# A change to a kernel

A Trainium2 kernel in raw Bass. Each change is traced through the code before it is run; then its result is given, and at the end why.

## The inputs

From the reference program:

~~~python
kernel_name = 'mk_perceiver_d1_seqx_r2_0635d6'
~~~

The reference program's inputs, by name, type and shape:

~~~text
x: float32 [32, 32, 1024]
ctx_512: float32 [32, 257, 256]
L0_xattn_Wq: float32 [1024, 1024]
L0_xattn_Wkv_expand: float32 [2048, 256]
L0_xattn_Wout: float32 [1024, 1024]
L0_attn_nu_log: float32 [128]
L0_attn_theta_log: float32 [128]
L0_attn_B_re: float32 [128, 1024]
L0_attn_B_im: float32 [128, 1024]
L0_attn_C_re: float32 [1024, 128]
L0_attn_C_im: float32 [1024, 128]
L0_attn_D: float32 [1024]
L0_ffn_in_gamma: float32 [1024]
L0_ffn_in_beta: float32 [1024]
L0_ffn_agg_w: float32 [1024, 1024]
L0_ffn_agg_b: float32 [1024]
L0_ffn_pn_gamma: float32 [1024]
L0_ffn_pn_beta: float32 [1024]
L0_ffn_d1_w: float32 [1024, 4096]
L0_ffn_d1_b: float32 [4096]
L0_ffn_d2_w: float32 [4096, 1024]
L0_ffn_d2_b: float32 [1024]
L0_ffn_bc_w: float32 [1024, 1024]
L0_ffn_bc_b: float32 [1024]
L0_ffn_gate_w: float32 [1024, 1024]
L0_ffn_gate_b: float32 [1024]
L0_ffn_out_gamma: float32 [1024]
L0_ffn_out_beta: float32 [1024]
~~~

## The kernel

This version passes the check below. Parts that the changes do not touch are left out, as marked.

~~~python
from contextlib import ExitStack
import concourse.bass as bass
from concourse import mybir
F32 = mybir.dt.float32
I32 = mybir.dt.int32
ALU = mybir.AluOpType
ACT = mybir.ActivationFunctionType
AX = mybir.AxisListType
P = 128
BANK = 512
TWO_PI = 6.283185307179586
MASKED = -1.0e38
LN_EPS = 1e-5
FFN_EPS = 1e-6
class Count:
    def __init__(self, sem):
        self.sem, self.n, self.term = sem, 0, 0
    def one(self, instruction, by=1):
        instruction.then_inc(self.sem, by)
        self.n += by
        return self.term + self.n
    def enter(self, turn, per_turn):
        self.start, self.per_turn, self.term = self.n, per_turn, turn * per_turn
    def leave(self, turns):
        assert self.n - self.start == self.per_turn, (self.n - self.start, self.per_turn)
        self.n, self.term = self.start + turns * self.per_turn, 0
def build(nc, x, ctx_512, Wq, Wkv, Wout, nu_log, theta_log, B_re, B_im, C_re, C_im, Dskip,
          in_gamma, in_beta, agg_w, agg_b, pn_gamma, pn_beta, d1_w, d1_b, d2_w, d2_b,
          bc_w, bc_b, gate_w, gate_b, out_gamma, out_beta, out):
    NB, SQ, D = x.shape
    L = ctx_512.shape[2]
    HEADS = 16
    HD = D // HEADS
    KD, KL = D // P, L // P
    BT = P // SQ
    G = NB // BT
    NST = nu_log.shape[0]
    HID = d1_w.shape[1]
    NJ = 4
    W4 = D // NJ
    H4 = HID // NJ
    STEPS = 4
    assert SQ == 32 and P == NST and L == 2 * P and W4 == 256 and H4 == 2 * BANK
    x_t = x.rearrange("b s d -> (b s) d").rearrange("(g p) d -> g p d", p=P)
    out_t = out.rearrange("b s d -> (b s) d").rearrange("(g p) d -> g p d", p=P)
    wo_t = Wout.rearrange("(g p) d -> g p d", p=P)
    with ExitStack() as ctx:
        mem = ctx.enter_context(nc.sbuf_tensor("mem", [P, 53200], F32))
        ps = ctx.enter_context(nc.psum_tensor("ps", [P, 8 * BANK], F32))
        top = [0]
        def take(cols, at=None):
            lo = top[0] if at is None else at
            if at is None:
                top[0] += cols
            assert lo + cols <= 53200, lo + cols
            return mem[:, lo:lo + cols]
        def shaped(ap, **dims):
            return ap.rearrange("p (" + " ".join(dims) + ") -> p " + " ".join(dims), **dims)
        R_WQ = 0
        R_WKV = KD * D
        R_O = R_WKV + KL * 2 * D
        R_WO = R_O + G * D
        R_BC = R_WO + KD * D
        R_T = R_BC + 4 * D
        wqT = shaped(take(KD * D, R_WQ), k=KD, n=D)
        wkvT = shaped(take(KL * 2 * D, R_WKV), k=KL, n=2 * D)
        o_all = shaped(take(G * D, R_O), g=G, n=D)
        woT = shaped(take(KD * D, R_WO), k=KD, n=D)
        bT = shaped(take(2 * D, R_BC), c=2, k=KD, n=NST)
        cT = shaped(take(2 * D, R_BC + 2 * D), c=2, n=D)
        gw = shaped(take(KD * D, R_WO), k=KD, n=D)
        raw = [take(D, R_T + i * D) for i in range(4)]
        qT = shaped(take(D, R_T + 4 * D), c=KD, t=P)
        kT = shaped(take(D, R_T + 5 * D), c=KD, t=P)
        v = take(D, R_T + 6 * D)
        ctx_in = take(L, R_T + 7 * D)
        ctxT = shaped(take(L, R_T + 7 * D + L), k=KL, t=P)
        raw_bc = take(4 * P, R_T + 7 * D + 2 * L)
        top[0] = R_T + 8 * D
        R_U = top[0]
        x_in = take(D)
        xn = take(D)
        xnT = shaped(take(D), k=KD, t=P)
        raw_wo = take(D)
        scores = shaped(take(HEADS * SQ), h=HEADS, k=SQ)
        probs = take(HEADS * SQ)
        probsT = shaped(take(HEADS * P), h=HEADS, q=P)
        o_st = take(D, R_T)
        oT = shaped(take(D, R_T + D), k=KD, t=P)
        xd = take(D, R_U + D)
        x2 = take(D, R_U + 2 * D)
        xd_last = take(D, R_U + 3 * D)
        x1 = take(D, R_U + 4 * D)
        x1n = take(D, R_U + 5 * D)
        x1nT = shaped(take(D, R_U + 6 * D), k=KD, t=P)
        top[0] = R_U + 7 * D
        R_STATE = top[0]
        state = [shaped(take(2 * BT * 48), c=2, b=BT, t=48) for _ in range(2)]
        stmp = shaped(take(2 * P), c=2, b=BT, t=SQ)
        R_H = top[0]
        hT = shaped(take(2 * P), c=2, b=BT, t=SQ)
        R_SKIP = top[0]
        dskip = take(D)
        zst = take(D, R_U)
        zT = shaped(take(D, R_U + D), k=KD, t=P)
        hid = take(H4, R_T)
        hidT = shaped(take(H4, R_T + D), c=H4 // P, m=P)
        th = take(W4, R_U + 4 * D)
        thb = take(W4, R_U + 4 * D + W4)
        tn = take(W4, R_U + 4 * D + 2 * W4)
        bcast = shaped(take(D, R_U + 5 * D), j=NJ, n=W4)
        gate_out = take(D, R_U + 5 * D)
        gate_bias = take(D, R_U + 6 * D)
        d1_bias = take(H4, R_SKIP)
        spread = shaped(take(G * P, R_STATE), g=G, t=P)
        tT = shaped(take(2 * P, R_H), c=2, m=P)
        back = shaped(take(G * 2 * D, R_WQ), t=G, w=2 * D)
        x_back, gate_back = back[:, :, 0:D], back[:, :, D:2 * D]
        t_z = [take(D, R_WO + i * D) for i in range(6)] + [take(D, R_O + (4 + i) * D) for i in range(2)]
        t_gamma = take(D, R_WO + 6 * D)
        t_beta = take(D, R_WO + 7 * D)
        packed_names = ["in_g", "in_b", "agg_b", "pn_g", "pn_b", "d2_b", "bc_b"]
        packed = {n: take(W4) for n in packed_names}
        ident = take(P)
        same_row = take(P)
        causal = take(SQ)
        group_mask = take(NJ)
        small = take(176)
        mvz = shaped(take(2 * G), g=G, c=2)
        zscale = take(G)
        zshift = take(G)
        SLOT = 2 * D
        ring = [take(SLOT, R_T + (1 + i) * SLOT) for i in range(3)] + [take(SLOT, R_WKV + SLOT)]
        resident = [take(SLOT, R_WQ + i * SLOT) for i in range(4)] + [take(SLOT, R_WKV), take(SLOT, R_U + 2 * D)] \
            + [take(SLOT, R_O + i * SLOT) for i in range(4)] + [take(SLOT, R_BC + i * SLOT) for i in range(2)]
        RING, RES = len(ring), len(resident)
        EARLY = 5
        D1P = 2 * KD
        D2P = HID // P // 2
        PIECES = D1P + D2P
# ... lines 141 to 154 left out
        s6f = small[:, 101:107]
        s24 = shaped(small[:, 107:131], j=NJ, c=6)
        ssmk = small[:, 131:133]
        powers8 = small[:, 133:141]
# ... lines 159 to 163 left out
        x2_d = nc.dram_tensor("x2_spill", [G, P, D], F32, kind="Internal").ap()
        gate_d = nc.dram_tensor("gate_spill", [G, P, D], F32, kind="Internal").ap()
        def bank(i, cols=BANK):
            return ps[:, i * BANK:i * BANK + cols]
        TA, TB = bank(0), bank(1)
        def sem(name):
            return ctx.enter_context(nc.semaphore(name))
# ... lines 171 to 176 left out
        dve_chain = sem("dve_chain")
        act_chain = sem("act_chain")
        pool_chain = sem("pool_chain")
        raw_in = [sem(f"raw_in{i}") for i in range(4)]
        x_loaded = sem("x_loaded")
        ctx_loaded = sem("ctx_loaded")
        wo_loaded = sem("wo_loaded")
# ... lines 184 to 186 left out
        b_full, b_free = sem("b_full"), sem("b_free")
# ... lines 188 to 196 left out
        pT_ready = sem("pT_ready")
        ost_ready = sem("ost_ready")
        y_full, y_read = sem("y_full"), sem("y_read")
        x1_ready = sem("x1_ready")
        x1n_ready = sem("x1n_ready")
        xd_ready = sem("xd_ready")
        bu_full, bu_evac = sem("bu_full"), sem("bu_evac")
        h_ready = sem("h_ready")
        c_full, c_read = sem("c_full"), sem("c_read")
        par_loaded = sem("par_loaded")
        gbias_loaded = sem("gbias_loaded")
# ... lines 208 to 210 left out
        res_in = sem("res_in")
        zv_ready, zr_ready = sem("zv_ready"), sem("zr_ready")
        st_in, st_full = sem("st_in"), sem("st_full")
        tn_ready = sem("tn_ready")
# ... lines 215 to 217 left out
        hsum_ready, hid_ready = sem("hsum_ready"), sem("hid_ready")
        g_full, g_read = sem("g_full"), sem("g_read")
        sig_ready = sem("sig_ready")
        x2_stored = sem("x2_stored")
        res_late = sem("res_late")
        th_loaded, zx_loaded = sem("th_loaded"), sem("zx_loaded")
        gate_stored = sem("gate_stored")
        back_in = [sem(f"back_in{i}") for i in range(2)]
        norm_arg, normed, scaled, skip_ready = sem("norm_arg"), sem("normed"), sem("scaled"), sem("skip_ready")
        bc_ready = sem("bc_ready")
        tail_in = sem("tail_in")
        bb_full, bb_read = sem("bb_full"), sem("bb_read")
        tz_ready = sem("tz_ready")
        fin_ready = sem("fin_ready")
        xd_half, bzero, tsum_ready = sem("xd_half"), sem("bzero"), sem("tsum_ready")
        zshift_ready, tz_used = sem("zshift_ready"), sem("tz_used")
        passed_dve, passed_pool, passed_pe = sem("passed_dve"), sem("passed_pool"), sem("passed_pe")
        out_done = sem("out_done")
        z_added, centred = sem("z_added"), sem("centred")
        block = ctx.enter_context(nc.Block())
        NA0 = NB0 = KD + 4
        PER_TILE = 3
        NB1 = NB0 + PER_TILE * G
        N_RING = PIECES - RES
        RESIDENT_Q = [1, 4, 7, 10, 12, 15, 18, 20, 23, 26, 28, 31]
        BC_DONE = 2 * (KD // 2) + STEPS * N_RING
        NB2 = NB1 + 2 * G
        AGG = KD // 2
        chunk_of = [(j, c) for j in range(NJ) for c in range(2)]
        def piece_source(q):
            if q < D1P:
                i, k = divmod(q, KD)
                return d1_w[k * P:(k + 1) * P, :].rearrange("p (j n) -> p j n", j=NJ)[:, :, i * BANK:(i + 1) * BANK]
            c, jp = divmod(q - D1P, 2)
            return d2_w.rearrange("(j c p) n -> p c j n", j=NJ, c=H4 // P)[:, c, 2 * jp:2 * jp + 2, :]
        def as_piece(slot, q):
            return shaped(slot, j=NJ, n=BANK) if q < D1P else shaped(slot, j=2, n=D)
        @block.sync
        def _(sp):
            def load_ctx(g):
                for j in range(BT):
                    sp.dma_start(ctx_in[32 * j:32 * j + SQ, :], ctx_512[g * BT + j, 0:SQ, :])\
                      .then_inc(ctx_loaded, 16)
            def load_prep(g):
                sp.dma_start(raw_wo, wo_t[g, :, :]).then_inc(wo_loaded, 16)
                for n, w in enumerate((C_re, C_im)):
                    sp.dma_start(raw_bc[:, n * P:(n + 1) * P], w[bass.ts(g, P), :]).then_inc(bc_loaded, 16)
                for n, w in enumerate((B_re, B_im)):
                    sp.dma_start(raw_bc[:, (2 + n) * P:(3 + n) * P], w[:, bass.ts(g, P)])\
                      .then_inc(bc_loaded, 16)
            sp.dma_start(x_in, x_t[0, :, :]).then_inc(x_loaded, 16)
            for n in range(KD + 4):
                s = n % 4
# ... lines 271 to 278 left out
                      .then_inc(raw_in[s], 16)
                if n == 3:
                    load_ctx(0)
            load_prep(0)
            sp.wait_ge(xn_ready, 1)
            sp.dma_start(x_in, x_t[1, :, :]).then_inc(x_loaded, 16)
            sp.dma_start(dskip, Dskip[None, :].broadcast_to([P, D])).then_inc(dskip_loaded, 16)
            def next_tile(it):
                sp.wait_ge(a_free, NA0 + PER_TILE * it + PER_TILE)
                sp.wait_ge(b_free, NB0 + PER_TILE * it + PER_TILE)
                load_ctx(it + 1)
                load_prep(it + 1)
                sp.wait_ge(xn_ready, it + 2)
            with sp.Fori(0, G - 2) as it:
                next_tile(it)
                sp.dma_start(x_in, x_t[it + 2, :, :]).then_inc(x_loaded, 16)
            next_tile(G - 2)
            sp.dma_start(x_in, x_t[0, :, :]).then_inc(x_loaded, 16)
            for name, w in (("in_g", in_gamma), ("in_b", in_beta), ("agg_b", agg_b), ("pn_g", pn_gamma),
                            ("pn_b", pn_beta), ("d2_b", d2_b), ("bc_b", bc_b)):
                for j in range(NJ):
                    sp.dma_start(packed[name][32 * j:32 * j + 32, :],
                                 w[None, j * W4:(j + 1) * W4].broadcast_to([32, W4])).then_inc(par_loaded, 16)
            bc_v = bc_w.rearrange("(n j p) d -> n p j d", j=2, p=P)
            def store_x2(g):
                sp.wait_ge(c_read, 2 * g + 3)
                sp.dma_start(x2_d[g, :, :], x2).then_inc(x2_stored, 16)
            sp.wait_ge(y_read, 2)
            sp.dma_start(x_in, x_t[1, :, :]).then_inc(x_loaded, 16)
            with sp.Fori(2, G) as g:
                sp.wait_ge(y_read, 2 * g)
                sp.dma_start(x_in, x_t[g, :, :]).then_inc(x_loaded, 16)
                store_x2(g - 2)
            store_x2(G - 2)
            sp.wait_ge(ost_ready, G)
            def load_resident(r):
                sp.dma_start(as_piece(resident[r], RESIDENT_Q[r]), piece_source(RESIDENT_Q[r])).then_inc(res_late, 16)
            load_resident(EARLY + 1)
            load_resident(EARLY + 2)
            sp.wait_ge(y_full, 2 * G)
            sp.dma_start(gw, gate_w.rearrange("(k p) n -> p k n", p=P)).then_inc(gw_loaded, 16)
            load_resident(EARLY + 3)
            store_x2(G - 1)
            load_resident(EARLY + 4)
            sp.wait_ge(x2_stored, 16 * G)
            last = x2_d.rearrange("g (b s) d -> (g b) s d", s=SQ)
            for j in range(NJ):
                sp.dma_start(th[32 * j:32 * j + 32, :], last[:, SQ - 1, j * W4:(j + 1) * W4])\
                  .then_inc(th_loaded, 16)
            sp.wait_ge(xd_ready, G)
            sp.dma_start(gate_bias, gate_b[None, :].broadcast_to([P, D])).then_inc(gbias_loaded, 16)
            for j in range(NJ):
                sp.dma_start(d1_bias[32 * j:32 * j + 32, :],
                             d1_b[None, j * H4:(j + 1) * H4].broadcast_to([32, H4])).then_inc(gbias_loaded, 16)
            sp.wait_ge(zv_ready, 1)
            for r in (EARLY, RES - 2, RES - 1):
                load_resident(r)
            with sp.Fori(0, STEPS) as step:
                m = 0
                for q in range(PIECES):
                    if q in RESIDENT_Q:
                        continue
                    s = (AGG + m) % RING
                    sp.wait_ge(slot_used, N_RING * step + AGG + m - RING + 1)
                    sp.dma_start(as_piece(ring[s], q), piece_source(q)).then_inc(slot_in[s], 16)
                    m += 1
            for n in range(AGG):
                m = AGG + STEPS * N_RING + n
                sp.wait_ge(slot_used, m - RING + 1)
                sp.dma_start(shaped(ring[m % RING], j=2, n=D), bc_v[n, :, :, :]).then_inc(slot_in[m % RING], 16)
            sp.wait_ge(g_read, 2 * G + 2)
            sp.dma_start(t_gamma, out_gamma[None, :].broadcast_to([P, D])).then_inc(tail_in, 16)
            sp.dma_start(t_beta, out_beta[None, :].broadcast_to([P, D])).then_inc(tail_in, 16)
            sp.wait_ge(gate_stored, 16 * (G + 1))
# ... lines 353 to 365 left out
        def _(pool):
            chain = Count(pool_chain)
            def then(instruction):
                pool.wait_ge(pool_chain, chain.one(instruction))
            def ones_where_zero(ap, base, pattern):
                return nc.gpsimd.affine_select(out=ap, in_=ap, compare_op=ALU.not_equal, fill=1.0, base=base,
                                               pattern=pattern, channel_multiplier=1)
# ... lines 373 to 376 left out
            then(nc.gpsimd.memset(half, 0.5))
            quad = shaped(probsT[:, 0, :], j=BT, k=SQ)
            then(nc.gpsimd.memset(quad, 0.0))
            then(nc.gpsimd.affine_select(out=quad, in_=quad, compare_op=ALU.is_ge, fill=MASKED, base=0,
                                         pattern=[[-SQ, BT], [-1, SQ]], channel_multiplier=1))
            for j in range(BT):
                then(nc.gpsimd.tensor_copy(causal[32 * j:32 * j + 32, :], quad[32 * j:32 * j + 32, j, :]))
            then(nc.gpsimd.memset(probsT, 0.0))
# ... lines 385 to 387 left out
            def power_of(dst, src, exponent):
                return nc.gpsimd.tensor_tensor(dst, src, exponent, ALU.pow)
            pool.wait_ge(var_ready, 1)
            power_of(rstd, veps, power).then_inc(rstd_ready, 1)
            pool.wait_ge(const_ready, 1)
            for j in range(NJ):
                then(nc.gpsimd.memset(group_mask[32 * j:32 * j + 32, j:j + 1], 1.0))
            then(nc.gpsimd.memset(same_row, 0.0))
            for m in range(1 - NJ, NJ - 1):
                then(ones_where_zero(same_row, 32 * m, [[-1, P]]))
            ones_where_zero(same_row, 32 * (NJ - 1), [[-1, P]]).then_inc(const_ready, 1)
            pool.wait_ge(ssm_pool, 1)
            power_of(gam, ssm[:, 12:13], half).then_inc(gam_ready, 1)
            with pool.Fori(1, G) as g:
                pool.wait_ge(var_ready, g + 1)
                power_of(rstd, veps, power).then_inc(rstd_ready, 1)
            def load_o(g):
                nc.gpsimd.tensor_copy(o_st, o_all[:, g, :]).then_inc(ost_ready, 1)
            def residual(g, xd=xd):
                pool.wait_ge(var_ready, G + g + 1)
                power_of(rstd, veps, power).then_inc(rstd_ready, 1)
                if xd is not xd_last:
                    pool.wait_ge(c_read, 2 * g + 1)
                pool.wait_ge(x1n_ready, g + 1)
                nc.gpsimd.tensor_tensor(xd, x1n, dskip, ALU.mult).then_inc(xd_half, 1)
                pool.wait_ge(xd_half, g + 1)
                nc.gpsimd.tensor_tensor(xd, xd, x1, ALU.add).then_inc(xd_ready, 1)
            pool.wait_ge(dskip_loaded, 16)
            pool.wait_ge(o_evac, 2)
# ... lines 417 to 425 left out
            residual(G - 1, xd_last)
            pool.wait_ge(zv_ready, 1)
            power_of(zscale, vz, powers8).then_inc(zr_ready, 1)
            pool.wait_ge(c_full, 2 * G)
# ... lines 430 to 442 left out
            def skipped(t):
                pool.wait_ge(tz_ready, t + 1)
                nc.gpsimd.tensor_tensor(x_back[:, t, :], x_back[:, t, :], t_beta, ALU.add).then_inc(skip_ready, 1)
# ... lines 446 to 456 left out
        def _(act):
            A = Count(a_free)
            qk, vv = Count(qk_evac), Count(v_evac)
            def copy(dst, src):
                return nc.scalar.activation(dst, src, ACT.Copy)
            def bank_a(dst, src=None):
                act.wait_ge(a_full, A.term + A.n + 1)
                A.one(copy(dst, shaped(TA, k=4, n=P) if src is None else src))
# ... lines 465 to 481 left out
            def transposed(g):
                bank_a(xnT[:, 0:4, :])
                bank_a(ctxT, shaped(TA[:, 0:L], k=KL, n=P))
            def projected(g):
                for dst in (qT, kT):
                    for f in range(2):
                        act.wait_ge(qk_full, qk.term + qk.n + 1)
                        qk.one(copy(dst[:, 4 * f:4 * f + 4, :], shaped(bank(2 + f), c=4, t=P)))
                    if dst is qT:
                        bank_a(woT[:, 4:8, bass.ts(g, P)])
                for n in range(2):
                    act.wait_ge(v_full, vv.term + vv.n + 1)
                    vv.one(copy(v[:, n * BANK:(n + 1) * BANK], bank(4 + n)))
            def exponentials(g):
                act.wait_ge(shifted_ready, g + 1)
                nc.scalar.activation(probs, scores.rearrange("p h k -> p (h k)"), ACT.Exp,
                                     scale=float(HD) ** -0.5).then_inc(exp_ready, 1)
# ... lines 499 to 504 left out
            transposed(1)
            with act.Fori(0, G - 2) as it:
                A.enter(it, PER_TILE), qk.enter(it, 4), vv.enter(it, 2)
                exponentials(it)
# ... lines 509 to 512 left out
            projected(G - 1)
            for r in range(EARLY):
                act.dma_start(as_piece(resident[r], RESIDENT_Q[r]), piece_source(RESIDENT_Q[r])).then_inc(res_in, 16)
            agg_v = agg_w.rearrange("(n j p) d -> n p j d", j=2, p=P)
            for m in (3, 0):
# ... lines 518 to 523 left out
            def bu(g):
                act.wait_ge(bu_full, g + 1)
                for c in range(2):
                    last = nc.scalar.activation(state[0][:, c, :, 16:16 + SQ],
                                                shaped(bank(6)[:, c * P:(c + 1) * P], b=BT, t=SQ),
                                                ACT.Copy, scale=gam)
                last.then_inc(bu_evac, 1)
            act.wait_ge(gam_ready, 1)
            act.sem_inc(bu_evac, 1)
            bank_a(oT[:, 0:4, :])
            with act.Fori(1, G - 1) as g:
                A.enter(g - 1, 2)
                bank_a(x1nT[:, 0:4, :])
# ... lines 537 to 544 left out
            def z_tile(dst, src, t):
                at = slice(t, t + 1) if isinstance(t, int) else bass.ds(t, 1)
                return nc.scalar.activation(dst, src, ACT.Identity, scale=zscale[:, at], bias=zshift[:, at])
            def z_load(t, transposed_before):
                act.wait_ge(b_full, transposed_before)
                act.dma_start(zst, x2_d[t, :, :]).then_inc(zx_loaded, 16)
            def z_norm(t):
                act.wait_ge(zx_loaded, 16 * t + 16)
                z_tile(zst, zst, t).then_inc(z_ready, 1)
            def gate_store(t):
                act.wait_ge(g_read, 2 * t + 4)
                act.dma_start(gate_d[t, :, :], gate_out).then_inc(gate_stored, 16)
            def before_hidden(step):
                bank_a(zT[:, 0:4, :])
                z_load(2 * step + 1, NB2 + 3 * step + 1)
                bank_a(tT, shaped(TA[:, 0:2 * P], c=2, m=P))
                z_norm(2 * step + 1)
                bank_a(zT[:, 0:4, :])
                gate_store(2 * step)
            def hidden(step, more):
                if more:
                    z_load(2 * step + 2, NB2 + 3 * step + 2)
                for i in range(2):
                    act.wait_ge(hsum_ready, 2 * step + i + 1)
                    part = hid[:, i * BANK:(i + 1) * BANK]
                    nc.scalar.activation(part, part, ACT.Gelu).then_inc(hid_ready, 1)
                bank_a(hidT[:, 0:4, :])
                if more:
                    z_norm(2 * step + 2)
                gate_store(2 * step + 1)
            act.wait_ge(x2_stored, 16 * G)
            z_load(0, NB2)
            act.wait_ge(zshift_ready, 1)
            z_norm(0)
            bank_a(tT, shaped(TA[:, 0:2 * P], c=2, m=P))
            before_hidden(0)
            with act.Fori(0, STEPS - 1) as step:
                A.enter(step, 4)
                hidden(step, True)
                before_hidden(step + 1)
                A.leave(STEPS - 1)
            hidden(STEPS - 1, False)
            bank_a(tT, shaped(TA[:, 0:2 * P], c=2, m=P))
            def sigmoid_and_z(t):
                act.wait_ge(back_in[t % 2], 32 * (t // 2 + 1))
                nc.scalar.activation(gate_back[:, t, :], gate_back[:, t, :], ACT.Sigmoid).then_inc(sig_ready, 1)
                z_tile(t_z[t], x_back[:, t, :], t).then_inc(tz_ready, 1)
            act.wait_ge(g_read, 2 * G + 2)
            for t in range(G):
                sigmoid_and_z(t)
        @block.vector
        def _(dve):
            chain = Count(dve_chain)
            B = Count(b_free)
            def then(instruction):
                dve.wait_ge(dve_chain, chain.one(instruction))
            def bank_b(dst, src=None):
                dve.wait_ge(b_full, B.term + B.n + 1)
                B.one(nc.vector.tensor_copy(dst, shaped(TB, k=4, n=P) if src is None else src))
            def settled():
                dve.sem_inc(passed_dve, 1)
            def moments(src, eps):
                for i in range(2):
                    ins = nc.vector.bn_stats(s6[:, i, :], src[:, i * BANK:(i + 1) * BANK])
                    chain.one(ins) if i == 0 else then(ins)
                settled()
                then(nc.vector.bn_aggr(mv, s6))
                nc.vector.tensor_scalar_add(veps, mv[:, 1:2], eps).then_inc(var_ready, 1)
            def norm(dst, src, n):
                dve.wait_ge(rstd_ready, n + 1)
                return nc.vector.tensor_scalar(dst, src, mv[:, 0:1], rstd, ALU.subtract, ALU.mult)
            def layer_norm(g):
                dve.wait_ge(x_loaded, 16 * g + 16)
                moments(x_in, LN_EPS)
                norm(xn, x_in, g).then_inc(xn_ready, 1)
            layer_norm(0)
            col = [ssm[:, i:i + 1] for i in range(20)]
# ... lines 622 to 666 left out
            def prepared_o(g):
                bank_b(woT[:, 0:4, bass.ts(g, P)])
            def prepared_bc(g):
                dve.wait_ge(b_full, B.term + B.n + 1)
                nc.vector.tensor_copy(cT[:, 0, bass.ts(g, P)], TB[:, 0:P])
                nc.vector.tensor_scalar_mul(cT[:, 1, bass.ts(g, P)], TB[:, P:2 * P], -1.0)
                B.one(nc.vector.tensor_copy(bT[:, :, g, :], shaped(TB[:, 2 * P:4 * P], c=2, n=P)))
            def softmax(g):
                dve.wait_ge(s_full, g + 1)
                mask = causal[:, None, :].broadcast_to([P, HEADS // 2, SQ])
                for e in range(2):
                    ins = tt(scores[:, e::2, :], shaped(bank(6 + e)[:, 0:BANK // 2], h=HEADS // 2, k=SQ), mask, ALU.add)
                    chain.one(ins) if e == 0 else ins.then_inc(s_read, 1)
                dve.wait_ge(s_read, g + 2)
                then(nc.vector.reduce_max(mx, scores, axis=AX.X))
                tt(scores, scores, mx[:, :, None].broadcast_to([P, HEADS, SQ]), ALU.subtract)\
                    .then_inc(shifted_ready, 1)
                dve.wait_ge(exp_ready, g + 1)
                then(nc.vector.reduce_sum(rs, shaped(probs, h=HEADS, k=SQ), axis=AX.X))
                then(nc.vector.reciprocal(ri, rs))
                for j in range(BT):
                    r = slice(32 * j, 32 * j + 32)
                    last = nc.vector.transpose(probsT[r, :, 32 * j:32 * j + SQ], probs[r, :])
                last.then_inc(pT_ready, 1)
            def attention_out(g):
                for n in range(2):
                    dve.wait_ge(o_full, 2 * g + n + 1)
                    tt(o_all[:, g, n * BANK:(n + 1) * BANK], bank(4 + n), ri[:, 8 * n:8 * n + 8, None].broadcast_to([P, 8, HD]), ALU.mult)\
                        .then_inc(o_evac, 1)
# ... lines 696 to 702 left out
            dve.sem_inc(s_read, 1)
            def attend(it, more):
                bank_b(xnT[:, 4:8, :])
                softmax(it)
                prepared_o(it + 1)
                if more:
                    layer_norm(it + 2)
                attention_out(it)
                prepared_bc(it + 1)
            with dve.Fori(0, G - 2) as it:
                B.enter(it, PER_TILE), chain.enter(it, 7)
                attend(it, True)
                B.leave(G - 2), chain.leave(G - 2)
            attend(G - 2, False)
            bank_b(oT[:, 4:8, :])
            softmax(G - 1)
            def residual(g, n, meanwhile=None):
                h = slice(n * BANK, (n + 1) * BANK)
                if n == 0:
                    dve.wait_ge(x_loaded, 16 * g + 16 * (G + 1))
                dve.wait_ge(y_full, 2 * g + n + 1)
                tt(x1[:, h], x_in[:, h], bank(2 + n), ALU.add).then_inc(y_read, 1)
                dve.wait_ge(y_read, 2 * g + n + 1)
                settled()
                ins = nc.vector.bn_stats(s6[:, n, :], x1[:, h])
                if n == 0:
                    chain.one(ins)
                    return
                then(ins)
                settled()
                then(nc.vector.bn_aggr(mv, s6))
                nc.vector.tensor_scalar_add(veps, mv[:, 1:2], LN_EPS).then_inc(var_ready, 1)
                if meanwhile:
                    meanwhile()
                norm(x1n, x1, G + g).then_inc(x1n_ready, 1)
            def recurrence(g, before=()):
                dve.wait_ge(bu_evac, g + 2)
                for l in range(5):
                    if l in before:
                        before[l]()
                    s, src, dst = 2 ** l, state[l % 2], state[(l + 1) % 2]
                    a, b, nb = (apow[:, l, i:i + 1] for i in range(3))
                    now, old = slice(16, 16 + SQ), slice(16 - s, 16 - s + SQ)
                    to = dst[:, :, :, now] if l < 4 else hT
                    then(stt(stmp.rearrange("p c b t -> p (c b) t"),
                             src.rearrange("p c b t -> p (c b) t")[:, :, old], a,
                             src.rearrange("p c b t -> p (c b) t")[:, :, now], ALU.mult, ALU.add))
                    chain.one(stt(to[:, 0], src[:, 1, :, old], nb, stmp[:, 0], ALU.mult, ALU.add))
                    ins = stt(to[:, 1], src[:, 0, :, old], b, stmp[:, 1], ALU.mult, ALU.add)
                    then(ins) if l < 4 else ins.then_inc(h_ready, 1)
            def add_states(g, first, more, xd=xd, at=4):
                dve.wait_ge(xd_ready, g + 1)
                if not first:
                    dve.wait_ge(x2_stored, 16 * g)
                for n in range(2):
                    h = slice(n * BANK, (n + 1) * BANK)
                    dve.wait_ge(c_full, 2 * g + n + 1)
                    tt(x2[:, h], xd[:, h], bank(at + n), ALU.add).then_inc(c_read, 1)
                if more:
                    bank_b(oT[:, 4:8, :])
                dve.wait_ge(c_read, 2 * g + 3)
                settled()
                for i in range(2):
                    ins = nc.vector.bn_stats(s6x[:, i, :], x2[:, i * BANK:(i + 1) * BANK])
                    chain.one(ins) if i == 0 else then(ins)
                settled()
                then(nc.vector.bn_aggr(mvx, s6x))
                chain.one(nc.vector.tensor_copy(mvz[:, g, :], mvx))
            dve.sem_inc(c_read, 1)
            residual(0, 0)
            attention_out(G - 1)
            residual(0, 1, lambda: bank_b(oT[:, 4:8, :]))
            def turn(g, first, more):
                bank_b(x1nT[:, 4:8, :])
                dve.wait_ge(xd_ready, g)
                residual(g, 0)
                recurrence(g - 1)
                residual(g, 1)
                add_states(g - 1, first, more)
            turn(1, True, True)
            with dve.Fori(2, G - 1) as g:
                B.enter(g - 2, 2), chain.enter(g - 2, 21)
                turn(g, False, True)
                B.leave(G - 3), chain.leave(G - 3)
            bank_b(x1nT[:, 4:8, :])
            dve.wait_ge(xd_ready, G - 1)
            residual(G - 1, 0)
            residual(G - 1, 1)
            recurrence(G - 2, {1: lambda: bank_b(x1nT[:, 4:8, :])})
            recurrence(G - 1, {4: lambda: dve.wait_ge(c_full, 2 * G - 2)})
            add_states(G - 2, False, False)
            add_states(G - 1, False, False, xd_last, 2)
            dve.wait_ge(dve_chain, chain.n)
            ts(vz, mvz[:, :, 1], LN_EPS, None, ALU.add).then_inc(zv_ready, 1)
            dve.wait_ge(zr_ready, 1)
            then(tt(zshift, mvz[:, :, 0], zscale, ALU.mult))
            ts(zshift, zshift, -1.0, None, ALU.mult).then_inc(zshift_ready, 1)
            st_n, p_n = Count(st_in), Count(p_read)
            def packed_norm(dst, src, eps, n, meanwhile=None):
                then(nc.vector.bn_stats(s6f, src))
                st_n.one(tt(s24, s6f[:, None, :].broadcast_to([P, NJ, 6]),
                            group_mask[:, :, None].broadcast_to([P, NJ, 6]), ALU.mult))
                if meanwhile:
                    meanwhile()
                dve.wait_ge(st_full, st_n.term + st_n.n)
                settled()
                then(nc.vector.bn_aggr(mv, bank(7)[:, 0:24]))
                nc.vector.tensor_scalar_add(veps, mv[:, 1:2], eps).then_inc(var_ready, 1)
                then(norm(dst, src, n))
            dve.wait_ge(par_loaded, 16 * 7 * NJ)
            dve.wait_ge(th_loaded, 16 * NJ)
            dve.wait_ge(const_ready, 2)
            packed_norm(tn, th, LN_EPS, 2 * G)
            packed_norm(thb, tn, FFN_EPS, 2 * G + 1)
            then(tt(thb, thb, packed["in_g"], ALU.mult))
            tt(tn, thb, packed["in_b"], ALU.add).then_inc(tn_ready, 1)
            dve.wait_ge(slot_used, AGG)
            then(tt(th, bank(6)[:, 0:W4], packed["agg_b"], ALU.add))
            dve.wait_ge(gbias_loaded, 16 * (1 + NJ))
            dve.sem_inc(g_read, 2)
            dve.sem_inc(gate_stored, 16)
            def gate_sum(t, n):
                h = slice(n * BANK, (n + 1) * BANK)
                dve.wait_ge(g_full, 2 * t + n + 1)
                if n == 0:
                    dve.wait_ge(gate_stored, 16 * t + 16)
                tt(gate_out[:, h], bank(4 + n), gate_bias[:, h], ALU.add).then_inc(g_read, 1)
            def hidden_sum(step, i):
                h = slice(i * BANK, (i + 1) * BANK)
                dve.wait_ge(hp_full, 2 * step + i + 1)
                tt(hid[:, h], bank(2 + i), d1_bias[:, h], ALU.add).then_inc(hsum_ready, 1)
            with dve.Fori(0, STEPS) as step:
                B.enter(step, 3), chain.enter(step, 6), st_n.enter(step, 1)
                packed_norm(tn, th, FFN_EPS, step + 2 * G + 2, lambda: bank_b(zT[:, 4:8, :]))
                then(tt(tn, tn, packed["pn_g"], ALU.mult))
                tt(tn, tn, packed["pn_b"], ALU.add).then_inc(tn_ready, 1)
                then(tt(thb, th, packed["d2_b"], ALU.add))
                gate_sum(2 * step, 0)
                hidden_sum(step, 0)
# ... lines 842 to 847 left out
                dve.wait_ge(p_full, step + 1)
                then(tt(th, bank(6)[:, 0:W4], thb, ALU.add))
                B.leave(STEPS), chain.leave(STEPS), st_n.leave(STEPS)
            nc.vector.tensor_copy(tn, th).then_inc(tn_ready, 1)
            dve.wait_ge(slot_used, BC_DONE)
            dve.wait_ge(bzero, 1)
            for j in range(NJ):
                r = slice(32 * j, 32 * j + 32)
                last = tt(bcast[r, j, :], bank(6)[r, 0:W4], packed["bc_b"][r, :], ALU.add)
            last.then_inc(bc_ready, 1)
            def gated(t):
                dve.wait_ge(sig_ready, t + 1)
                for n in range(2):
                    h = slice(n * BANK, (n + 1) * BANK)
                    dve.wait_ge(bb_full, 2 * t + n + 1)
                    tt(gate_back[:, t, h], bank(2 + 2 * (t % 2) + n), gate_back[:, t, h], ALU.mult).then_inc(bb_read, 1)
            def finish(t):
                dve.wait_ge(rstd_ready, t + (2 * G + STEPS + 3))
                dve.wait_ge(skip_ready, t + 1)
                dve.wait_ge(centred, t + 1)
                stt(x_back[:, t, :], gate_back[:, t, :], t_rstd[t % 2], x_back[:, t, :], ALU.mult, ALU.add)\
                    .then_inc(fin_ready, 1)
# ... lines 870 to 895 left out
        def _(pe):
            A, B = Count(a_full), Count(b_full)
            def four(fulls, free, dst, blocks):
                if not (isinstance(fulls.term, int) and fulls.term + fulls.n == 0):
                    pe.wait_ge(free, fulls.term + fulls.n)
                for i, b in enumerate(blocks):
                    last = nc.tensor.transpose(dst[:, i * P:(i + 1) * P], b, ident)
                fulls.one(last)
            def bank_a(*blocks):
                four(A, a_free, TA, blocks)
            def bank_b(*blocks):
                four(B, b_free, TB, blocks)
            def cols(ap, *ks):
                return [ap[:, k * P:(k + 1) * P] for k in ks]
            def product(dst, lhsTs, rhss):
                for k, (l, r) in enumerate(zip(lhsTs, rhss)):
                    last = nc.tensor.matmul(dst, l, r, start=(k == 0), stop=(k == len(lhsTs) - 1))
                return last
# ... lines 914 to 925 left out
            def transposes(g):
                pe.wait_ge(xn_ready, g + 1)
                bank_a(*cols(xn, 0, 1, 2, 3))
                bank_b(*cols(xn, 4, 5, 6, 7))
                pe.wait_ge(ctx_loaded, 16 * BT * g + 16 * BT)
                bank_a(*cols(ctx_in, 0, 1))
            def prepare_bc(g):
                pe.wait_ge(bc_loaded, 64 * g + 64)
                bank_b(*cols(raw_bc, 0, 1, 2, 3))
            def heads_product(f, w, acts, ks):
                for c in range(4 * f, 4 * f + 4):
                    last = product(bank(2 + f)[:, (c % 4) * P:(c % 4 + 1) * P],
                                   [w[:, k, c * P:(c + 1) * P] for k in range(ks)],
                                   [acts[:, k, :] for k in range(ks)])
                last.then_inc(qk_full, 1)
            def queries(g, first):
                pe.wait_ge(a_free, A.term + A.n)
                pe.wait_ge(b_free, B.term + B.n)
                for f in range(2):
                    if not first:
                        pe.wait_ge(qk_evac, 4 * g - 1 + f)
                    heads_product(f, wqT, xnT, KD)
                    if f == 0:
                        pe.wait_ge(wo_loaded, 16 * g + 16)
                        bank_b(*cols(raw_wo, 0, 1, 2, 3))
                bank_a(*cols(raw_wo, 4, 5, 6, 7))
            def keys(g):
                for f in range(2):
                    pe.wait_ge(qk_evac, 4 * g + f + 1)
                    heads_product(f, wkvT, ctxT, KL)
            def values(g, first):
                for n in range(2):
                    if not first:
                        pe.wait_ge(o_evac, 2 * g - 1 + n)
                    product(bank(4 + n), [ctxT[:, k, :] for k in range(KL)],
                            [wkvT[:, k, D + n * BANK:D + (n + 1) * BANK] for k in range(KL)]).then_inc(v_full, 1)
            def score(g):
                pe.wait_ge(qk_evac, 4 * g + 4)
                pe.wait_ge(s_read, g + 1)
                pe.sem_inc(passed_pe, 1)
                for c in range(KD):
                    for e in range(2):
                        for j in range(BT):
                            r, t = slice(64 * e, 64 * e + HD), slice(32 * j, 32 * j + SQ)
                            last = nc.tensor.matmul(bank(6 + e)[t, c * SQ:(c + 1) * SQ], qT[r, c, t], kT[r, c, t],
                                                    start=True, stop=True)
                last.then_inc(s_full, 1)
            def weighted(g):
                pe.wait_ge(pT_ready, g + 1)
                pe.wait_ge(v_evac, 2 * g + 2)
                for n in range(2):
                    for h in range(8 * n, 8 * n + 8):
                        last = nc.tensor.matmul(bank(4 + n)[:, (h % 8) * HD:(h % 8 + 1) * HD], probsT[:, h, :],
                                                v[:, h * HD:(h + 1) * HD], start=True, stop=True)
                    last.then_inc(o_full, 1)
            transposes(0)
            queries(0, True)
# ... lines 983 to 995 left out
            def load_o(g):
                pe.wait_ge(ost_ready, g + 1)
                bank_a(*cols(o_st, 0, 1, 2, 3))
                bank_b(*cols(o_st, 4, 5, 6, 7))
            def project(g, n, first=False):
                if not first:
                    pe.wait_ge(y_read, 2 * g - 1 + n)
                product(bank(2 + n), [oT[:, k, :] for k in range(KD)],
                        [woT[:, k, n * BANK:(n + 1) * BANK] for k in range(KD)]).then_inc(y_full, 1)
            def transpose_x1n(g):
                pe.wait_ge(x1n_ready, g + 1)
                bank_a(*cols(x1n, 0, 1, 2, 3))
                bank_b(*cols(x1n, 4, 5, 6, 7))
            def inputs(g):
                pe.wait_ge(bu_evac, g + 1)
                pe.wait_ge(a_free, A.term + A.n)
                pe.wait_ge(b_free, B.term + B.n)
                for c in range(2):
                    last = product(bank(6)[:, c * P:(c + 1) * P], [bT[:, c, k, :] for k in range(KD)],
                                   [x1nT[:, k, :] for k in range(KD)])
                last.then_inc(bu_full, 1)
            def outputs(g, first, at=4):
                pe.wait_ge(h_ready, g + 1)
                for n in range(2):
                    if not first:
                        pe.wait_ge(c_read, 2 * g + n)
                    product(bank(at + n), [hT[:, c].rearrange("p b t -> p (b t)") for c in range(2)],
                            [cT[:, c, n * BANK:(n + 1) * BANK] for c in range(2)]).then_inc(c_full, 1)
# ... lines 1024 to 1039 left out
            def turn(g):
                transpose_x1n(g - 1)
                project(g, 0)
                inputs(g - 1)
                project(g, 1)
                outputs(g - 1, False)
                load_o(g + 1)
# ... lines 1047 to 1056 left out
            outputs(G - 2, False)
            pe.wait_ge(y_read, 2 * G)
            outputs(G - 1, True, 2)
            pe.wait_ge(const_ready, 2)
            fills = [Count(s) for s in slot_in]
            used = Count(slot_used)
            def stats(n):
                pe.wait_ge(st_in, n)
                nc.tensor.matmul(bank(7)[:, 0:24], same_row, small[:, 107:131], start=True, stop=True)\
                    .then_inc(st_full, 1)
            def transposed_thought(n):
                pe.wait_ge(tn_ready, n)
                bank_a(*cols(tn, 0, 1))
            def streamed(s):
                fills[s].n += 16
                pe.wait_ge(slot_in[s], fills[s].term + fills[s].n)
# ... lines 1073 to 1089 left out
            rows_product(0)
            pe.wait_ge(res_in, 16 * EARLY)
            pe.wait_ge(gw_loaded, 16)
            def z_transposes(t):
                pe.wait_ge(z_ready, t + 1)
                bank_a(*cols(zst, 0, 1, 2, 3))
                bank_b(*cols(zst, 4, 5, 6, 7))
            def gate_product(t, u):
                n, k = divmod(u, KD)
                if k == 0:
                    pe.wait_ge(g_read, 2 * t + n + 1)
                last = nc.tensor.matmul(bank(4 + n), zT[:, k, :], gw[:, k, n * BANK:(n + 1) * BANK],
                                        start=(k == 0), stop=(k == KD - 1))
                if k == KD - 1:
                    last.then_inc(g_full, 1)
            def gates(t, lo, hi):
                for u in range(lo, hi):
                    gate_product(t, u)
            def next_piece(q, m):
                if q in RESIDENT_Q:
                    return as_piece(resident[RESIDENT_Q.index(q)], q), m
                streamed((AGG + m) % RING)
                return as_piece(ring[(AGG + m) % RING], q), m + 1
            with pe.Fori(0, STEPS) as step:
# ... lines 1114 to 1125 left out
                for q in range(D1P):
                    i, k = divmod(q, KD)
                    if q == RESIDENT_Q[EARLY]:
                        pe.wait_ge(res_late, 16 * (RES - EARLY))
                    piece, m = next_piece(q, m)
                    for j in range(NJ):
# ... lines 1132 to 1134 left out
                    if k == KD - 1:
                        last.then_inc(hp_full, 1)
                    else:
                        used.one(last) if q not in RESIDENT_Q else None
# ... lines 1139 to 1155 left out
                for q in range(D1P, PIECES):
# ... lines 1157 to 1167 left out
                    if q == PIECES - 1:
                        last.then_inc(p_full, 1)
                    elif q not in RESIDENT_Q:
                        used.one(last)
# ... lines 1172 to 1188 left out
_INS = ["x", "ctx_512", "L0_xattn_Wq", "L0_xattn_Wkv_expand", "L0_xattn_Wout", "L0_attn_nu_log",
# ... lines 1190 to 1193 left out
def kernel(**inputs):
# ... lines 1195 to 1200 left out
    for name in _INS:
        a = _np.ascontiguousarray(inputs[name])
        arrays[f"in_{name}_dram"] = a
        args.append(nc.dram_tensor(f"in_{name}_dram", a.shape, _mybir.dt.from_np(a.dtype), kind="ExternalInput").ap())
    shape = inputs["x"].shape
    args.append(nc.dram_tensor("out_0_dram", shape, _mybir.dt.float32, kind="ExternalOutput").ap())
# ... lines 1207 to 1210 left out
~~~

## The check

Each version is built for the chip and then run in the instruction-level simulator with its race detector on. The run must end, and the outputs must be finite and agree with the reference within bounds. A version can fail by a data race, a semaphore race, a deadlock, NaN or inf, wrong values, a read of memory that it has not written, or a refusal by the build. The simulator fills memory that was never written with NaN and refuses most reads of bytes that still belong to an earlier tile.

## Change 1, to the kernel above

~~~diff
--- before.py
+++ after.py
@@ -90,6 +90,7 @@
         xd = take(D, R_U + D)
         x2 = take(D, R_U + 2 * D)
         xd_last = take(D, R_U + 3 * D)
+        x2_last = x_in
         x1 = take(D, R_U + 4 * D)
         x1n = take(D, R_U + 5 * D)
         x1nT = shaped(take(D, R_U + 6 * D), k=KD, t=P)
@@ -239,7 +240,7 @@
         PER_TILE = 3
         NB1 = NB0 + PER_TILE * G
         N_RING = PIECES - RES
-        RESIDENT_Q = [1, 4, 7, 10, 12, 15, 18, 20, 23, 26, 28, 31]
+        RESIDENT_Q = [1, 4, 7, 10, 12, 15, 18, 20, 22, 24, 28, 31]
         BC_DONE = 2 * (KD // 2) + STEPS * N_RING
         NB2 = NB1 + 2 * G
         AGG = KD // 2
@@ -300,32 +301,41 @@
                     sp.dma_start(packed[name][32 * j:32 * j + 32, :],
                                  w[None, j * W4:(j + 1) * W4].broadcast_to([32, W4])).then_inc(par_loaded, 16)
             bc_v = bc_w.rearrange("(n j p) d -> n p j d", j=2, p=P)
-            def store_x2(g):
+            def store_x2(g, x2=x2):
                 sp.wait_ge(c_read, 2 * g + 3)
                 sp.dma_start(x2_d[g, :, :], x2).then_inc(x2_stored, 16)
-            sp.wait_ge(y_read, 2)
-            sp.dma_start(x_in, x_t[1, :, :]).then_inc(x_loaded, 16)
-            with sp.Fori(2, G) as g:
+            def next_x(g):
                 sp.wait_ge(y_read, 2 * g)
                 sp.dma_start(x_in, x_t[g, :, :]).then_inc(x_loaded, 16)
-                store_x2(g - 2)
-            store_x2(G - 2)
-            sp.wait_ge(ost_ready, G)
             def load_resident(r):
                 sp.dma_start(as_piece(resident[r], RESIDENT_Q[r]), piece_source(RESIDENT_Q[r])).then_inc(res_late, 16)
-            load_resident(EARLY + 1)
-            load_resident(EARLY + 2)
+            next_x(1)
+            d2_v = d2_w.rearrange("(j c p) n -> p c j n", j=NJ, c=H4 // P)
+            with sp.Fori(1, G // 2) as i:
+                next_x(2 * i)
+                store_x2(2 * i - 2)
+                next_x(2 * i + 1)
+                store_x2(2 * i - 1)
+                sp.wait_ge(ost_ready, 2 * i)
+                sp.dma_start(shaped(mem[:, bass.ds(i * SLOT + (R_O - SLOT), SLOT)], j=2, n=D),
+                             d2_v[:, bass.ds(i, 1), 0:2, :].rearrange("p c j n -> p (c j) n")).then_inc(res_late, 16)
+            sp.wait_ge(ost_ready, G)
+            load_resident(EARLY + 4)
             sp.wait_ge(y_full, 2 * G)
             sp.dma_start(gw, gate_w.rearrange("(k p) n -> p k n", p=P)).then_inc(gw_loaded, 16)
-            load_resident(EARLY + 3)
-            store_x2(G - 1)
-            load_resident(EARLY + 4)
-            sp.wait_ge(x2_stored, 16 * G)
+            store_x2(G - 2)
             last = x2_d.rearrange("g (b s) d -> (g b) s d", s=SQ)
+            old = NB - BT
+            sp.wait_ge(xd_ready, G)
+            sp.wait_ge(x2_stored, 16 * (G - 1))
             for j in range(NJ):
-                sp.dma_start(th[32 * j:32 * j + 32, :], last[:, SQ - 1, j * W4:(j + 1) * W4])\
+                sp.dma_start(th[32 * j:32 * j + old, :], last[0:old, SQ - 1, j * W4:(j + 1) * W4])\
                   .then_inc(th_loaded, 16)
-            sp.wait_ge(xd_ready, G)
+            sp.wait_ge(c_read, 2 * G + 1)
+            for j in range(NJ):
+                sp.dma_start(th[32 * j + old:32 * j + 32, :], x2_last[SQ - 1::SQ, j * W4:(j + 1) * W4])\
+                  .then_inc(th_loaded, 16)
+            store_x2(G - 1, x2_last)
             sp.dma_start(gate_bias, gate_b[None, :].broadcast_to([P, D])).then_inc(gbias_loaded, 16)
             for j in range(NJ):
                 sp.dma_start(d1_bias[32 * j:32 * j + 32, :],
@@ -573,6 +583,7 @@
                     z_norm(2 * step + 2)
                 gate_store(2 * step + 1)
             act.wait_ge(x2_stored, 16 * G)
+            act.wait_ge(zv_ready, 1)
             z_load(0, NB2)
             act.wait_ge(zshift_ready, 1)
             z_norm(0)
@@ -750,9 +761,9 @@
                     chain.one(stt(to[:, 0], src[:, 1, :, old], nb, stmp[:, 0], ALU.mult, ALU.add))
                     ins = stt(to[:, 1], src[:, 0, :, old], b, stmp[:, 1], ALU.mult, ALU.add)
                     then(ins) if l < 4 else ins.then_inc(h_ready, 1)
-            def add_states(g, first, more, xd=xd, at=4):
+            def add_states(g, first, more, xd=xd, at=4, x2=x2):
                 dve.wait_ge(xd_ready, g + 1)
-                if not first:
+                if not first and x2 is not x2_last:
                     dve.wait_ge(x2_stored, 16 * g)
                 for n in range(2):
                     h = slice(n * BANK, (n + 1) * BANK)
@@ -791,7 +802,7 @@
             recurrence(G - 2, {1: lambda: bank_b(x1nT[:, 4:8, :])})
             recurrence(G - 1, {4: lambda: dve.wait_ge(c_full, 2 * G - 2)})
             add_states(G - 2, False, False)
-            add_states(G - 1, False, False, xd_last, 2)
+            add_states(G - 1, False, False, xd_last, 2, x2_last)
             dve.wait_ge(dve_chain, chain.n)
             ts(vz, mvz[:, :, 1], LN_EPS, None, ALU.add).then_inc(zv_ready, 1)
             dve.wait_ge(zr_ready, 1)
@@ -810,7 +821,7 @@
                 nc.vector.tensor_scalar_add(veps, mv[:, 1:2], eps).then_inc(var_ready, 1)
                 then(norm(dst, src, n))
             dve.wait_ge(par_loaded, 16 * 7 * NJ)
-            dve.wait_ge(th_loaded, 16 * NJ)
+            dve.wait_ge(th_loaded, 32 * NJ)
             dve.wait_ge(const_ready, 2)
             packed_norm(tn, th, LN_EPS, 2 * G)
             packed_norm(thb, tn, FFN_EPS, 2 * G + 1)
~~~

### Trace

1. The diff, in order.
 - `x2_last = x_in` is a new name for the columns at R_U.
 - `RESIDENT_Q` entries 8 and 9 become 22 and 24 (from 23 and 26).
 - SP: `store_x2` takes a source. The x loop runs two tiles a trip and issues one late resident load per trip. The loads into `th` split into 28 rows from DRAM and 4 rows from `x2_last`. The last store reads `x2_last`. Waits on `ost_ready`, `xd_ready`, `x2_stored` and `c_read` move.
 - ACT: `zv_ready` is waited before `z_load(0)`.
 - DVE: `add_states` takes `x2`, and the last call writes `x2_last` without the `x2_stored` wait. The `th_loaded` target becomes `32 * NJ`.

2. Sizes. W4 = 256 gives D = 1024, KD = 8, and H4 = 2 * BANK gives HID = 4096. SQ = 32 gives BT = 4. The eight `t_z` tiles and 32-row groups give G = 8, NB = 32. R_O = 12288, R_WO = 20480, R_T = 32768, R_U = 40960, SLOT = 2048, D1P = 16, PIECES = 32.

3. Do the dynamic loads match the table? At i = 1 the destination is 12288, `resident[6]`, with q = 18. `divmod(18 - 16, 2)` gives c = 1, jp = 0, and the source takes c = 1, j 0:2. At i = 2 it is 14336 with q = 20, c = 2. At i = 3 it is 16384 with q = 22, c = 3. `load_resident(EARLY + 4)` is slot 9, q = 24, c = 4. The contents agree. The source merges a c axis of size 1 with j, so no stride conflict has meaning; the builder's handling is not printed.

4. Is `res_late` complete? Three in the loop, one for slot 9, and slots 5, 10, 11 make seven. PE waits `16 * (RES - EARLY)` = 112. N_RING stays 20, and q = 7, 15 and 31, whose ends do not count `slot_used`, remain resident. Lines 1114 to 1167 are partly left out.

5. Are the o tiles free? Slot i covers o tiles 2i-2 and 2i-1, and `sp.wait_ge(ost_ready, 2 * i)` follows Pool's copies of both. Trip 3 waits 6 for tiles 4 and 5. Tiles 6 and 7 wait for `ost_ready, G`. Each DMA follows its readers.

6. Loop order. `next_x(1)`, then i = 1: x2, store 0, x3, store 1; i = 2: x4, store 2, x5, store 3; i = 3: x6, store 4, x7, store 5. That is the old order, and `x_loaded` still ends at 256, which `residual(7, 0)` requires.

7. Can the later store 6 hang anything? It follows `y_full` 16. `project(7, 1)` needs `y_read` 14, supplied by `residual(6, 1)`, and not store 6. `add_states(6)` waits `x2_stored` 96, the six stores of the loop. `add_states(7)` no longer waits for store 6. `xd_ready` 8 comes from Pool, whose last residual skips the `c_read` wait. No cycle appears.

8. May DVE write `x2_last` over x_in? Its last reads are the two additions of `residual(7, n)`, each followed by `dve.wait_ge(y_read, 2 * g + n + 1)` on the same engine. No x load remains outstanding, since all 256 were waited for.

9. Does `th` overwrite live x1? `th` lies at R_U + 4096, inside x1. Pool's last x1 read increments `xd_ready`, and SP now waits `xd_ready, G` before the first `th` load. The DVE readers lead to `x1n_ready`, which Pool waited for.

10. Rows and counts. `last[0:28]` is tiles 0 to 6, written before `x2_stored` reaches 112, when only seven stores have been issued. `x2_last[SQ-1::SQ]` is partitions 31, 63, 95, 127, the last positions of the four batches of tile 7, going to rows 28 to 31. `c_read` 17 is reached by `add_states(7)` (1 + 16). Eight DMAs give `th_loaded` 128, which is `32 * NJ`.

11. Removed waits. SP no longer waits `x2_stored, 16 * G` before resident 5 at R_U + 2D. That slot holds x2, whose store 6 is waited for by 112, and `xd_last`, read by DVE before `zv_ready`. The loads of `gate_bias` and `d1_bias` come after `c_read` 17, which follows the last uses of `x1nT` and `dskip`. Both close.

12. Which accesses still use R_U when ACT loads `zst`? `zst = take(D, R_U)` is the same memory as `x2_last`. Its readers are now the DVE `bn_stats` of `add_states(7)`, store 7, and the four DMAs `sp.dma_start(th[32 * j + old:...], x2_last[SQ - 1::SQ, ...])`. ACT waits `x2_stored` 128, which covers store 7, then `zv_ready`, which covers DVE.

13. What covers the four small reads? Their increments go to `th_loaded`. Its only printed wait is `dve.wait_ge(th_loaded, 32 * NJ)`, and it stands after DVE has issued `zv_ready` and `zshift_ready`. `z_load(0, NB2)` also waits `b_full`, whose count NB2 is reached with the x1n transposes and so carries nothing from `th`. No semaphore path joins the reads' completion to the write of `zst`, which goes out on ACT's queue.

14. Does queue order close it? The four reads were issued on SP before store 7. The Trainium skill, on DMA, says that within one queue of one SDMA engine a completing later descriptor means that an earlier one has finished reading. A 4-row copy would use the lowest four engines, and the 128-row store all sixteen, so silicon has an argument for safety. The same page says that the ordering an author has is the completion semaphore, and that completion is not FIFO per issuing engine. The check is the simulator's race detector, and the kernel orders its other reuse of SBUF under a DMA by that DMA's own count, as with `x2_stored` and `gate_stored`. Whether the detector carries a store's completion back to earlier DMAs of its queue is not shown. Before the change `th` read only DRAM, so no such pair existed.

15. Affected bytes: rows 31, 63, 95 and 127 of R_U, all 1024 columns. The `zst` load writes every partition there. A read that came late would put tile 0 values into `th`.

16. Weighing. Counts, rows, resident contents and waits elsewhere hold. The one pair without a semaphore is the SP reads of `x2_last` into `th` against ACT's load of `zst`, a write after read on the same SBUF bytes. Only the read order of SP's rings stands between them, and the detector may or may not credit that. The forecast is a data race reported at the first `z_load`, with a pass possible if the simulator treats the SP queue as in order.

Verdict before the run: it fails with a data race (chance of passing: 44 in 100).

### Result

The version passed the check.

## Why change 1 passed

A near version failed with a data race:

~~~text
RaceCondition: Single-core race (core 0)
WRITE(mem) without proper synchronization with prior op READ(mem) which is DVE instruction #472, but this WRITE is only synchronized with DVE instructions through #471. The current op is SDMA packets on HWDGE queue of Activation (qActDynamicHW) engines 0,1,2,3,4,5,6,7,8,9,10,11,12,13,14,15 (#11 on engine 0).
Prior Instruction I-1734 : DVE BNStats out=[dt.float32@mem_set+52676:[[53200, 128], [1, 6]]] in=[dt.float32@mem_set+40960:[[53200, 128], [1, 512]]]  update:S[dve_chain]++1
[cut]
~~~

From that version to this one:

~~~diff
--- before.py
+++ after.py
@@ -584,4 +584,5 @@
                 gate_store(2 * step + 1)
             act.wait_ge(x2_stored, 16 * G)
+            act.wait_ge(zv_ready, 1)
             z_load(0, NB2)
             act.wait_ge(zshift_ready, 1)
~~~

The easiest place to break is the new double use of the columns at R_U = 40960. `x2_last = x_in` is read there by the `bn_stats` of `add_states(G - 1, False, False, xd_last, 2, x2_last)`, and `zst` is loaded there by ACT. Before the change x2 of the last tile lay at R_U + 2D, so `zst` did not touch it.

`act.wait_ge(x2_stored, 16 * G)` covers the last store. That store waits only for `c_read`, which the additions raise before the `bn_stats`. The near version has this wait but not the one on `zv_ready`, and its message names DVE #472, `BNStats` reading 512 columns at 40960, with synchronization only through #471. The added `act.wait_ge(zv_ready, 1)` closes it: `ts(vz, ...)` raises `zv_ready` after `dve.wait_ge(dve_chain, chain.n)`, which counts both `bn_stats`.

The four small SP reads of `x2_last` precede the last store on the same queue. The Trainium skill, on DMA, states that within one queue of one engine a completing later descriptor means an earlier one has finished reading. By its rule for k they would use engines 0 to 3, which the 128-row store also uses. That is likely why no race appears there; no message names that pair.

On a chip. No chip run of this version is shown, and a pass in the simulator leaves that open.

The trace in hindsight. Steps 14 and 16 went wrong, and step 13 was incomplete. Step 13 says "No semaphore path joins the reads' completion to the write of `zst`"; that holds for semaphores alone, but together with the queue order `x2_stored` gives a path, because `store_x2(G - 1, x2_last)` follows the four reads on SP. Step 14 stated the rule on finished reads, and found the reads' four engines among the store's sixteen, then set it aside with the sentence that completion is not FIFO per issuing engine. That warning concerns a later DMA on fewer engines and an earlier one on more; here the later DMA uses all sixteen. The hazard is also a write after a read, which is exactly the ordering the rule grants. The printed issue order and shapes showed this before the run.

Step 12 was right: it named the DVE reader and the `zv_ready` wait that covers it, but step 16 did not give it as the riskiest access.

To carry over. When a buffer is moved onto memory that a later DMA load overwrites, list every reader and ask which wait covers each: a store's semaphore covers reads issued before it on the same queue and engines, but not a compute engine's reads that follow the count the store waited for.
